# First full version of the bag-of-items two-layer MLP: fp8 one-hot counting, float32r split first layer, fp32 second layer, hand-written semaphores on five engines

A Trainium2 kernel in raw Bass, reviewed for correctness before it was run.

## The reference

~~~python
import numpy as np
import jax
import jax.numpy as jnp
def _softmax(x, axis=-1):
    return jax.nn.softmax(x, axis=axis)
def _gelu(x):
    return jax.nn.gelu(x, approximate=True)
def _silu(x):
    return jax.nn.silu(x)
def _sigmoid(x):
    return jax.nn.sigmoid(x)
def _layernorm(x, axis=-1, eps=1e-05):
    m = jnp.mean(x, axis=axis, keepdims=True)
    v = jnp.var(x, axis=axis, keepdims=True)
    return (x - m) / jnp.sqrt(v + eps)
def _scatter_add(tgt, idx, src, axis=0):
    return tgt.at[idx].add(src)
def _segment_sum(src, seg, n):
    return jax.ops.segment_sum(src, seg, n)
kernel_name = 'mk_rec_standalone_d1_rec_r8_5c6e7b'
def setup_inputs(seed: int=0):
    np.random.seed(seed)
    _w = jnp.asarray
    def _rec_inputs():
        import jax
        import jax.numpy as jnp
        _rk = jax.random.key(seed)
        r_x = jnp.stack([jax.random.randint(jax.random.fold_in(jax.random.fold_in(_rk, 1), 0), (2048,), 8, 4992, jnp.int32), jax.random.randint(jax.random.fold_in(jax.random.fold_in(_rk, 1), 1), (2048,), 138, 40001, jnp.int32), jax.random.randint(jax.random.fold_in(jax.random.fold_in(_rk, 1), 2), (2048,), 9, 39986, jnp.int32), jax.random.randint(jax.random.fold_in(jax.random.fold_in(_rk, 1), 3), (2048,), 140, 39909, jnp.int32), jax.random.randint(jax.random.fold_in(jax.random.fold_in(_rk, 1), 4), (2048,), 46, 39997, jnp.int32), jax.random.randint(jax.random.fold_in(jax.random.fold_in(_rk, 1), 5), (2048,), 73, 39997, jnp.int32), jax.random.randint(jax.random.fold_in(jax.random.fold_in(_rk, 1), 6), (2048,), 49, 39958, jnp.int32), jax.random.randint(jax.random.fold_in(jax.random.fold_in(_rk, 1), 7), (2048,), 4, 39877, jnp.int32), jax.random.randint(jax.random.fold_in(jax.random.fold_in(_rk, 1), 8), (2048,), 36, 39950, jnp.int32), jax.random.randint(jax.random.fold_in(jax.random.fold_in(_rk, 1), 9), (2048,), 10, 39885, jnp.int32), jax.random.randint(jax.random.fold_in(jax.random.fold_in(_rk, 1), 10), (2048,), 24, 39999, jnp.int32), jax.random.randint(jax.random.fold_in(jax.random.fold_in(_rk, 1), 11), (2048,), 47, 39985, jnp.int32), jax.random.randint(jax.random.fold_in(jax.random.fold_in(_rk, 1), 12), (2048,), 60, 39917, jnp.int32), jax.random.randint(jax.random.fold_in(jax.random.fold_in(_rk, 1), 13), (2048,), 60, 39998, jnp.int32), jax.random.randint(jax.random.fold_in(jax.random.fold_in(_rk, 1), 14), (2048,), 14, 39940, jnp.int32), jax.random.randint(jax.random.fold_in(jax.random.fold_in(_rk, 1), 15), (2048,), 71, 39977, jnp.int32), jax.random.randint(jax.random.fold_in(jax.random.fold_in(_rk, 1), 16), (2048,), 103, 39989, jnp.int32), jax.random.randint(jax.random.fold_in(jax.random.fold_in(_rk, 1), 17), (2048,), 2, 39995, jnp.int32), jax.random.randint(jax.random.fold_in(jax.random.fold_in(_rk, 1), 18), (2048,), 94, 39954, jnp.int32), jax.random.randint(jax.random.fold_in(jax.random.fold_in(_rk, 1), 19), (2048,), 70, 39990, jnp.int32), jax.random.randint(jax.random.fold_in(jax.random.fold_in(_rk, 1), 20), (2048,), 27, 39993, jnp.int32), jax.random.randint(jax.random.fold_in(jax.random.fold_in(_rk, 1), 21), (2048,), 0, 39970, jnp.int32), jax.random.randint(jax.random.fold_in(jax.random.fold_in(_rk, 1), 22), (2048,), 94, 40001, jnp.int32), jax.random.randint(jax.random.fold_in(jax.random.fold_in(_rk, 1), 23), (2048,), 17, 39986, jnp.int32), jax.random.randint(jax.random.fold_in(jax.random.fold_in(_rk, 1), 24), (2048,), 38, 39995, jnp.int32), jax.random.randint(jax.random.fold_in(jax.random.fold_in(_rk, 1), 25), (2048,), 7, 40001, jnp.int32), jax.random.randint(jax.random.fold_in(jax.random.fold_in(_rk, 1), 26), (2048,), 18, 39962, jnp.int32), jax.random.randint(jax.random.fold_in(jax.random.fold_in(_rk, 1), 27), (2048,), 20, 39979, jnp.int32), jax.random.randint(jax.random.fold_in(jax.random.fold_in(_rk, 1), 28), (2048,), 11, 4998, jnp.int32), jax.random.randint(jax.random.fold_in(jax.random.fold_in(_rk, 1), 29), (2048,), 49, 39977, jnp.int32), jax.random.randint(jax.random.fold_in(jax.random.fold_in(_rk, 1), 30), (2048,), 3, 4991, jnp.int32), jax.random.randint(jax.random.fold_in(jax.random.fold_in(_rk, 1), 31), (2048,), 12, 39945, jnp.int32), jax.random.randint(jax.random.fold_in(jax.random.fold_in(_rk, 1), 32), (2048,), 47, 4995, jnp.int32), jax.random.randint(jax.random.fold_in(jax.random.fold_in(_rk, 1), 33), (2048,), 14, 39985, jnp.int32), jax.random.randint(jax.random.fold_in(jax.random.fold_in(_rk, 1), 34), (2048,), 165, 39881, jnp.int32), jax.random.randint(jax.random.fold_in(jax.random.fold_in(_rk, 1), 35), (2048,), 73, 39988, jnp.int32), jax.random.randint(jax.random.fold_in(jax.random.fold_in(_rk, 1), 36), (2048,), 22, 39949, jnp.int32), jax.random.randint(jax.random.fold_in(jax.random.fold_in(_rk, 1), 37), (2048,), 22, 39997, jnp.int32), jax.random.randint(jax.random.fold_in(jax.random.fold_in(_rk, 1), 38), (2048,), 15, 39877, jnp.int32), jax.random.randint(jax.random.fold_in(jax.random.fold_in(_rk, 1), 39), (2048,), 1, 39991, jnp.int32), jax.random.randint(jax.random.fold_in(jax.random.fold_in(_rk, 1), 40), (2048,), 70, 39853, jnp.int32), jax.random.randint(jax.random.fold_in(jax.random.fold_in(_rk, 1), 41), (2048,), 11, 4999, jnp.int32), jax.random.randint(jax.random.fold_in(jax.random.fold_in(_rk, 1), 42), (2048,), 164, 39998, jnp.int32), jax.random.randint(jax.random.fold_in(jax.random.fold_in(_rk, 1), 43), (2048,), 67, 39857, jnp.int32), jax.random.randint(jax.random.fold_in(jax.random.fold_in(_rk, 1), 44), (2048,), 7, 39999, jnp.int32), jax.random.randint(jax.random.fold_in(jax.random.fold_in(_rk, 1), 45), (2048,), 61, 39929, jnp.int32), jax.random.randint(jax.random.fold_in(jax.random.fold_in(_rk, 1), 46), (2048,), 0, 39986, jnp.int32), jax.random.randint(jax.random.fold_in(jax.random.fold_in(_rk, 1), 47), (2048,), 15, 4999, jnp.int32), jax.random.randint(jax.random.fold_in(jax.random.fold_in(_rk, 1), 48), (2048,), 80, 4989, jnp.int32), jax.random.randint(jax.random.fold_in(jax.random.fold_in(_rk, 1), 49), (2048,), 69, 39999, jnp.int32), jax.random.randint(jax.random.fold_in(jax.random.fold_in(_rk, 1), 50), (2048,), 113, 39998, jnp.int32), jax.random.randint(jax.random.fold_in(jax.random.fold_in(_rk, 1), 51), (2048,), 110, 39911, jnp.int32), jax.random.randint(jax.random.fold_in(jax.random.fold_in(_rk, 1), 52), (2048,), 36, 39989, jnp.int32), jax.random.randint(jax.random.fold_in(jax.random.fold_in(_rk, 1), 53), (2048,), 24, 39998, jnp.int32), jax.random.randint(jax.random.fold_in(jax.random.fold_in(_rk, 1), 54), (2048,), 25, 39946, jnp.int32), jax.random.randint(jax.random.fold_in(jax.random.fold_in(_rk, 1), 55), (2048,), 50, 40001, jnp.int32), jax.random.randint(jax.random.fold_in(jax.random.fold_in(_rk, 1), 56), (2048,), 42, 39958, jnp.int32), jax.random.randint(jax.random.fold_in(jax.random.fold_in(_rk, 1), 57), (2048,), 45, 39978, jnp.int32), jax.random.randint(jax.random.fold_in(jax.random.fold_in(_rk, 1), 58), (2048,), 49, 39983, jnp.int32), jax.random.randint(jax.random.fold_in(jax.random.fold_in(_rk, 1), 59), (2048,), 28, 39996, jnp.int32), jax.random.randint(jax.random.fold_in(jax.random.fold_in(_rk, 1), 60), (2048,), 30, 5000, jnp.int32), jax.random.randint(jax.random.fold_in(jax.random.fold_in(_rk, 1), 61), (2048,), 28, 39947, jnp.int32), jax.random.randint(jax.random.fold_in(jax.random.fold_in(_rk, 1), 62), (2048,), 24, 39973, jnp.int32), jax.random.randint(jax.random.fold_in(jax.random.fold_in(_rk, 1), 63), (2048,), 5, 39983, jnp.int32), jax.random.randint(jax.random.fold_in(jax.random.fold_in(_rk, 1), 64), (2048,), 12, 39940, jnp.int32), jax.random.randint(jax.random.fold_in(jax.random.fold_in(_rk, 1), 65), (2048,), 72, 39998, jnp.int32), jax.random.randint(jax.random.fold_in(jax.random.fold_in(_rk, 1), 66), (2048,), 10, 39991, jnp.int32), jax.random.randint(jax.random.fold_in(jax.random.fold_in(_rk, 1), 67), (2048,), 5, 4993, jnp.int32), jax.random.randint(jax.random.fold_in(jax.random.fold_in(_rk, 1), 68), (2048,), 3, 39993, jnp.int32), jax.random.randint(jax.random.fold_in(jax.random.fold_in(_rk, 1), 69), (2048,), 9, 39966, jnp.int32), jax.random.randint(jax.random.fold_in(jax.random.fold_in(_rk, 1), 70), (2048,), 35, 39986, jnp.int32), jax.random.randint(jax.random.fold_in(jax.random.fold_in(_rk, 1), 71), (2048,), 0, 39997, jnp.int32), jax.random.randint(jax.random.fold_in(jax.random.fold_in(_rk, 1), 72), (2048,), 10, 39951, jnp.int32), jax.random.randint(jax.random.fold_in(jax.random.fold_in(_rk, 1), 73), (2048,), 3, 4988, jnp.int32), jax.random.randint(jax.random.fold_in(jax.random.fold_in(_rk, 1), 74), (2048,), 13, 39857, jnp.int32), jax.random.randint(jax.random.fold_in(jax.random.fold_in(_rk, 1), 75), (2048,), 40, 39921, jnp.int32), jax.random.randint(jax.random.fold_in(jax.random.fold_in(_rk, 1), 76), (2048,), 17, 39957, jnp.int32), jax.random.randint(jax.random.fold_in(jax.random.fold_in(_rk, 1), 77), (2048,), 19, 39996, jnp.int32), jax.random.randint(jax.random.fold_in(jax.random.fold_in(_rk, 1), 78), (2048,), 32, 4996, jnp.int32), jax.random.randint(jax.random.fold_in(jax.random.fold_in(_rk, 1), 79), (2048,), 32, 39930, jnp.int32), jax.random.randint(jax.random.fold_in(jax.random.fold_in(_rk, 1), 80), (2048,), 78, 39980, jnp.int32), jax.random.randint(jax.random.fold_in(jax.random.fold_in(_rk, 1), 81), (2048,), 7, 39921, jnp.int32), jax.random.randint(jax.random.fold_in(jax.random.fold_in(_rk, 1), 82), (2048,), 39, 39957, jnp.int32), jax.random.randint(jax.random.fold_in(jax.random.fold_in(_rk, 1), 83), (2048,), 29, 39953, jnp.int32), jax.random.randint(jax.random.fold_in(jax.random.fold_in(_rk, 1), 84), (2048,), 2, 39861, jnp.int32), jax.random.randint(jax.random.fold_in(jax.random.fold_in(_rk, 1), 85), (2048,), 33, 39916, jnp.int32), jax.random.randint(jax.random.fold_in(jax.random.fold_in(_rk, 1), 86), (2048,), 76, 39910, jnp.int32), jax.random.randint(jax.random.fold_in(jax.random.fold_in(_rk, 1), 87), (2048,), 9, 39828, jnp.int32), jax.random.randint(jax.random.fold_in(jax.random.fold_in(_rk, 1), 88), (2048,), 74, 4998, jnp.int32), jax.random.randint(jax.random.fold_in(jax.random.fold_in(_rk, 1), 89), (2048,), 30, 4991, jnp.int32), jax.random.randint(jax.random.fold_in(jax.random.fold_in(_rk, 1), 90), (2048,), 82, 39965, jnp.int32), jax.random.randint(jax.random.fold_in(jax.random.fold_in(_rk, 1), 91), (2048,), 19, 39979, jnp.int32), jax.random.randint(jax.random.fold_in(jax.random.fold_in(_rk, 1), 92), (2048,), 17, 39999, jnp.int32), jax.random.randint(jax.random.fold_in(jax.random.fold_in(_rk, 1), 93), (2048,), 5, 39971, jnp.int32), jax.random.randint(jax.random.fold_in(jax.random.fold_in(_rk, 1), 94), (2048,), 39, 39930, jnp.int32), jax.random.randint(jax.random.fold_in(jax.random.fold_in(_rk, 1), 95), (2048,), 10, 40001, jnp.int32), jax.random.randint(jax.random.fold_in(jax.random.fold_in(_rk, 1), 96), (2048,), 77, 39930, jnp.int32), jax.random.randint(jax.random.fold_in(jax.random.fold_in(_rk, 1), 97), (2048,), 88, 39930, jnp.int32), jax.random.randint(jax.random.fold_in(jax.random.fold_in(_rk, 1), 98), (2048,), 0, 39969, jnp.int32), jax.random.randint(jax.random.fold_in(jax.random.fold_in(_rk, 1), 99), (2048,), 3, 39988, jnp.int32)], axis=1)
        return r_x
    r_x = _rec_inputs()
    def _L0_rec_setup():
        import jax, jax.numpy as jnp
        import numpy as np
        B, M, N, D, C = (1024, 100, 5000, 256, 625)
        key = jax.random.key(seed)
        ks = jax.random.split(key, 5)
        x = jax.random.randint(ks[0], (B, M), 0, N + 1)
        s1 = 1.0 / np.sqrt(N).astype(np.float32)
        W1 = jax.random.uniform(ks[1], (D, N), minval=-s1, maxval=s1, dtype=jnp.float32)
        b1 = jax.random.uniform(ks[2], (D,), minval=-s1, maxval=s1, dtype=jnp.float32)
        s2 = 1.0 / np.sqrt(D).astype(np.float32)
        W2 = jax.random.uniform(ks[3], (C, D), minval=-s2, maxval=s2, dtype=jnp.float32)
        b2 = jax.random.uniform(ks[4], (C,), minval=-s2, maxval=s2, dtype=jnp.float32)
        return {'x': x, 'W1': W1, 'b1': b1, 'W2': W2, 'b2': b2}
    _L0_rec_all = _L0_rec_setup()
    _L0_rec_in = {k: v for k, v in _L0_rec_all.items() if k in ('W1', 'b1', 'W2', 'b2')}
    del _L0_rec_all
    return {'r_x': r_x, 'L0_rec_W1': _L0_rec_in['W1'], 'L0_rec_b1': _L0_rec_in['b1'], 'L0_rec_W2': _L0_rec_in['W2'], 'L0_rec_b2': _L0_rec_in['b2']}
def reference(r_x, L0_rec_W1, L0_rec_b1, L0_rec_W2, L0_rec_b2):
    import jax
    import jax.numpy as jnp
    def _L0_rec_ref(x, W1, b1, W2, b2):
        import jax, jax.numpy as jnp
        import numpy as np
        B, M, N, D, C = (1024, 100, 5000, 256, 625)
        b, n = (x.shape[0], W1.shape[1])
        bipr = jnp.zeros((b, n + 1), jnp.float32)
        bipr = bipr.at[jnp.arange(b)[:, None], x].set(1.0)
        bipr = bipr[:, :-1]
        h = bipr @ W1.T + b1
        return h @ W2.T + b2
    y = _L0_rec_ref(r_x, L0_rec_W1, L0_rec_b1, L0_rec_W2, L0_rec_b2)
    return y
_drawn_inputs = setup_inputs
def setup_inputs(seed=0):
    import zlib
    import numpy as np
    out = dict(_drawn_inputs(seed))
    spreads = {}
    factors = {}
    for name, (base, spread) in spreads.items():
        noise = np.random.default_rng([zlib.crc32(name.encode()), seed]).standard_normal(out[name].shape)
        drawn = base * np.exp(spread * noise) if base else spread * noise
        out[name] = jnp.asarray(drawn.astype(out[name].dtype))
    for name, factor in factors.items():
        out[name] = (out[name] * factor).astype(out[name].dtype)
    return out
~~~

## The kernel

A first version; none has passed the check yet.

The kernel turns each row's 100 indices into fp8 one-hot bytes packed in int32 words, counts them with small matmuls into PSUM, and takes the sign so that repeated items count once. The first layer multiplies these 0/1 hits by W1 split into a high and a low float32r part, which keeps fp32-like accuracy at the faster matmul rate. W1 streams in through three staging slots while the first row tiles are already being encoded. The second layer runs in fp32 after a PE transpose, and all stages overlap across row tiles with double buffers and counting semaphores.

~~~python
import concourse.bass as bass
from concourse import mybir
from contextlib import ExitStack
def bag_mlp_kernel(nc: bass.Bass, x_t: bass.AP, w1_t: bass.AP, b1: bass.AP, w2_t: bass.AP, b2: bass.AP,
                   out: bass.AP):
    fp32, f32r = mybir.dt.float32, mybir.dt.float32r
    i32, fp8 = mybir.dt.int32, mybir.dt.float8e4
    ALU = mybir.AluOpType
    ACT = mybir.ActivationFunctionType
    P = 128
    M, ROWS = x_t.shape
    N, D = w1_t.shape
    C = w2_t.shape[1]
    NT = ROWS // P
    KT = -(-N // P)
    TAIL = N - (KT - 1) * P
    DC = D // P
    DROPPED = N
    ONE_BITS = 0x42600000
    STEP_BITS = 0x0C000000
    LO_WORDS = P // 4
    HI_WORDS = KT // 4
    WORDS = LO_WORDS + HI_WORDS
    GROUPS = 8
    GR = P // GROUPS
    CW = 64
    KG = KT // GROUPS
    WCH = KG
    NWCH = KT // WCH
    STAGES = 3
    CS = [0, (C + 1) // 2, C]
    HT_COL = 320
    ctx = ExitStack()
    with ctx:
        def sb(name, shape, dt):
            return ctx.enter_context(nc.sbuf_tensor(name, shape, dt))
        def sem(name):
            return ctx.enter_context(nc.semaphore(name))
        w1_parts = sb("w1_parts", [P, KT, 2, D], f32r)
        w1_stage = sb("w1_stage", [P, STAGES, WCH, D], fp32)
        hits = sb("hits", [P, 2, KT, P], f32r)
        onehot = sb("onehot", [P, 2, P, WORDS], i32)
        x_sb = sb("x_sb", [P, ROWS], i32)
        x_clamped = sb("x_clamped", [P, P], i32)
        x_wrap = sb("x_wrap", [P, P], i32)
        x_index = sb("x_index", [P, P], i32)
        lo_key = sb("lo_key", [P, P], i32)
        hi_key = sb("hi_key", [P, P], i32)
        lo_bits = sb("lo_bits", [P, P], i32)
        hi_bits = sb("hi_bits", [P, P], i32)
        w2_sb = sb("w2_sb", [P, DC, C], fp32)
        b1_sb = sb("b1_sb", [P, DC], fp32)
        b2_sb = sb("b2_sb", [P, C], fp32)
        ident = sb("ident", [P, P], fp32)
        h_high = sb("h_high", [P, D], fp32)
        h_sb = sb("h_sb", [P, D], fp32)
        ht_sb = sb("ht_sb", [P, DC, P], fp32)
        y_sb = sb("y_sb", [P, 2, C], fp32)
        counts = ctx.enter_context(nc.psum_tensor("counts", [P, 2, GR, CW], fp32))
        h_ps = ctx.enter_context(nc.psum_tensor("h_ps", [P, 2, 2 * D], fp32))
        y_ps = ctx.enter_context(nc.psum_tensor("y_ps", [P, 2, 512], fp32))
        x_landed = [sem("x_first_landed"), sem("x_rest_landed")]
        w_landed = [sem(f"w_landed{s}") for s in range(STAGES)]
        tail_zeroed = sem("tail_zeroed")
        small_landed = sem("small_landed")
        ident_made = sem("ident_made")
        w_high = sem("w_high")
        w_ready = sem("w_ready")
        prep = sem("prep")
        onehot_ready = sem("onehot_ready")
        counted = sem("counted")
        hit_ready = sem("hit_ready")
        first_done = sem("first_done")
        high_copied = sem("high_copied")
        h_ready = sem("h_ready")
        ht_done = sem("ht_done")
        ht_ready = sem("ht_ready")
        y_done = sem("y_done")
        y_ready = sem("y_ready")
        stored = [sem("stored0"), sem("stored1")]
        onehot8 = onehot[:, :, :, :].bitcast(fp8)
        block = ctx.enter_context(nc.Block())
        @block.sync
        def _(sp):
            sp.dma_start(x_sb[0:M, 0:P], x_t[:, 0:P]).then_inc(x_landed[0], 16)
            for c in range(NWCH):
                s = c % STAGES
                if c >= STAGES:
                    sp.wait_ge(w_ready, c - STAGES + 1)
                k0 = c * WCH
                full = WCH if c < NWCH - 1 else WCH - 1
                src = w1_t[k0 * P:(k0 + full) * P, :].rearrange("(k p) d -> p k d", p=P)
                sp.dma_start(w1_stage[:, s, 0:full, :], src).then_inc(w_landed[s], 16)
                if c == NWCH - 1:
                    sp.wait_ge(tail_zeroed, 1)
                    sp.dma_start(w1_stage[0:TAIL, s, full, :], w1_t[(KT - 1) * P:N, :]).then_inc(w_landed[s], 16)
                if c == 0:
                    sp.dma_start(x_sb[0:M, P:ROWS], x_t[:, P:ROWS]).then_inc(x_landed[1], 16)
            sp.dma_start(w2_sb[:, :, :], w2_t.rearrange("(c p) n -> p c n", p=P)).then_inc(small_landed, 16)
            sp.dma_start(b1_sb[:, :], b1).then_inc(small_landed, 16)
            sp.dma_start(b2_sb[:, :], b2.rearrange("(a n) -> a n", a=1).broadcast_to([P, C])).then_inc(small_landed, 16)
            with sp.Fori(0, NT // 2) as i:
                for s in range(2):
                    sp.wait_ge(y_ready, 2 * i + s + 1)
                    sp.dma_start(out[bass.ds((2 * i + s) * P, P), :], y_sb[:, s, :]).then_inc(stored[s], 16)
            for s in range(2):
                sp.wait_ge(stored[s], 16 * (NT // 2))
        @block.gpsimd
        def _(pool):
            nc.gpsimd.memset(ident[:, :], 0.0).then_inc(ident_made, 1)
            pool.wait_ge(ident_made, 1)
            nc.gpsimd.affine_select(out=ident[:, :], in_=ident[:, :], compare_op=ALU.not_equal, fill=1.0,
                                    base=0, pattern=[[-1, P]], channel_multiplier=1).then_inc(ident_made, 1)
            pool.wait_ge(w_ready, NWCH - STAGES)
            nc.gpsimd.memset(w1_stage[:, (NWCH - 1) % STAGES, WCH - 1, :], 0.0).then_inc(tail_zeroed, 1)
        def w_arrived(eng, c):
            eng.wait_ge(w_landed[c % STAGES], 16 * (c // STAGES + 1 + (c == NWCH - 1)))
        @block.scalar
        def _(act):
            def split_high(c):
                w_arrived(act, c)
                nc.scalar.activation(w1_parts[:, c * WCH:(c + 1) * WCH, 0, :], w1_stage[:, c % STAGES, :, :],
                                     ACT.Copy).then_inc(w_high, 1)
            def make_hits(t, par, g):
                act.wait_ge(counted, t * GROUPS + g + 1)
                nc.scalar.activation(hits[:, par, :, g * GR:(g + 1) * GR],
                                     counts[:, g % 2, :, 0:KT].rearrange("p r k -> p k r"),
                                     ACT.Sign).then_inc(hit_ready, 1)
            def copy_high(t, par):
                act.wait_ge(first_done, t + 1)
                act.wait_ge(h_ready, t)
                nc.scalar.activation(h_high[:, :], h_ps[:, par, 0:D], ACT.Copy).then_inc(high_copied, 1)
            def add_b1(t):
                act.wait_ge(ht_done, t + 1)
                for c in range(DC):
                    nc.scalar.activation(ht_sb[:, c, :], y_ps[:, c, HT_COL:HT_COL + P], ACT.Identity,
                                         bias=b1_sb[:, c:c + 1]).then_inc(ht_ready, 1)
            def tile(t, par, first=False, last=False):
                for g in range(GROUPS):
                    if first:
                        split_high(g)
                    if g == 0 and not last:
                        if not first:
                            act.wait_ge(first_done, t)
                    if g == 0 and not first:
                        copy_high(t - 1, 1 - par)
                    if not last:
                        make_hits(t + 1, 1 - par, g)
                    if g == 2 and not first:
                        add_b1(t - 1)
            act.wait_ge(small_landed, 48)
            for g in range(GROUPS):
                make_hits(0, 0, g)
            tile(0, 0, first=True)
            with act.Fori(0, (NT - 2) // 2) as i:
                tile(2 * i + 1, 1)
                tile(2 * i + 2, 0)
            tile(NT - 1, (NT - 1) % 2, last=True)
            copy_high(NT - 1, (NT - 1) % 2)
            add_b1(NT - 1)
        @block.vector
        def _(dve):
            steps = 9
            def keys(t):
                n = [0]
                def step(ins):
                    n[0] += 1
                    ins.then_inc(prep, 1)
                def sofar():
                    dve.wait_ge(prep, steps * t + n[0])
                sl = x_sb[0:M, bass.ds(t * P, P)]
                step(nc.vector.tensor_scalar(x_clamped[0:M, :], sl, -8192.0, 8191.0, ALU.max, ALU.min))
                sofar()
                step(nc.vector.tensor_scalar(x_wrap[0:M, :], x_clamped[0:M, :], 0.0, float(DROPPED + 1),
                                             ALU.is_lt, ALU.mult))
                sofar()
                step(nc.vector.tensor_tensor(x_index[0:M, :], x_clamped[0:M, :], x_wrap[0:M, :], ALU.add))
                sofar()
                step(nc.vector.tensor_scalar(lo_bits[0:M, :], x_index[0:M, :], 26, STEP_BITS,
                                             ALU.logical_shift_left, ALU.bitwise_and))
                step(nc.vector.tensor_scalar(hi_bits[0:M, :], x_index[0:M, :], 19, STEP_BITS,
                                             ALU.logical_shift_left, ALU.bitwise_and))
                step(nc.vector.tensor_scalar(lo_key[0:M, :], x_index[0:M, :], P - 4, None, ALU.bitwise_and))
                step(nc.vector.tensor_scalar(hi_key[0:M, :], x_index[0:M, :], -4 * P, None, ALU.bitwise_and))
                sofar()
                step(nc.vector.tensor_scalar(lo_bits[0:M, :], lo_bits[0:M, :], ONE_BITS, None, ALU.bitwise_or))
                step(nc.vector.tensor_scalar(hi_bits[0:M, :], hi_bits[0:M, :], ONE_BITS, None, ALU.bitwise_or))
                sofar()
                assert n[0] == steps
            def encode(t, par, before=None):
                keys(t)
                if before is not None:
                    dve.wait_ge(counted, before)
                for w in range(WORDS):
                    lo = w < LO_WORDS
                    key, bits = (lo_key, lo_bits) if lo else (hi_key, hi_bits)
                    value = 4 * w if lo else 4 * P * (w - LO_WORDS)
                    last = nc.vector.scalar_tensor_tensor(onehot[0:M, par, :, w], key[0:M, :], float(value),
                                                          bits[0:M, :].bitcast(fp32), ALU.is_equal, ALU.mult)
                last.then_inc(onehot_ready, 1)
            def split_low(c):
                w_arrived(dve, c)
                dve.wait_ge(w_high, c + 1)
                nc.vector.tensor_tensor(w1_parts[:, c * WCH:(c + 1) * WCH, 1, :], w1_stage[:, c % STAGES, :, :],
                                        w1_parts[:, c * WCH:(c + 1) * WCH, 0, :].bitcast(fp32),
                                        ALU.subtract).then_inc(w_ready, 1)
            def add_parts(t, par):
                dve.wait_ge(high_copied, t + 1)
                dve.wait_ge(ht_done, t)
                nc.vector.tensor_tensor(h_sb[:, :], h_ps[:, par, D:2 * D], h_high[:, :], ALU.add).then_inc(h_ready, 1)
            def add_b2(t, par, stores=None):
                dve.wait_ge(y_done, t + 1)
                if stores is not None:
                    dve.wait_ge(stored[par], stores)
                for c in range(2):
                    last = nc.vector.tensor_tensor(y_sb[:, par, CS[c]:CS[c + 1]], y_ps[:, c, 0:CS[c + 1] - CS[c]],
                                                   b2_sb[:, CS[c]:CS[c + 1]], ALU.add)
                last.then_inc(y_ready, 1)
            dve.wait_ge(x_landed[0], 16)
            encode(0, 0)
            dve.wait_ge(x_landed[1], 16)
            encode(1, 1)
            for c in range(NWCH):
                split_low(c)
            dve.wait_ge(small_landed, 48)
            encode(2, 0, before=GROUPS)
            add_parts(0, 0)
            encode(3, 1, before=2 * GROUPS)
            add_b2(0, 0)
            add_parts(1, 1)
            encode(4, 0, before=3 * GROUPS)
            add_b2(1, 1)
            with dve.Fori(1, (NT - 4) // 2) as i:
                for par, t in ((0, 2 * i), (1, 2 * i + 1)):
                    add_parts(t, par)
                    encode(t + 3, 1 - par, before=(t + 2) * GROUPS)
                    add_b2(t, par, stores=16 * i)
            for t in range(NT - 4, NT):
                add_parts(t, t % 2)
                if t + 3 < NT:
                    encode(t + 3, 1 - t % 2, before=(t + 2) * GROUPS)
                add_b2(t, t % 2, stores=16 * (t // 2))
        @block.tensor
        def _(pe):
            def count(t, par, g, free=None):
                if g == 0:
                    pe.wait_ge(onehot_ready, t + 1)
                if free is not None:
                    pe.wait_ge(hit_ready, free)
                for r in range(GR):
                    row = g * GR + r
                    last = nc.tensor.matmul(counts[:, g % 2, r, 0:KT], onehot8[0:M, par, row, 0:P],
                                            onehot8[0:M, par, row, P:P + KT], start=True, stop=True)
                last.then_inc(counted, 1)
            def first_layer(t, par, g):
                for k in range(g * KG, (g + 1) * KG):
                    last = nc.tensor.matmul(h_ps[:, par, :], hits[:, par, k, :],
                                            w1_parts[:, k, :, :].rearrange("p a d -> p (a d)"),
                                            start=(k == 0), stop=(k == KT - 1))
                if g == GROUPS - 1:
                    last.then_inc(first_done, 1)
            def transposes(t):
                pe.wait_ge(h_ready, t + 1)
                if not isinstance(t, int) or t > 0:
                    pe.wait_ge(y_ready, t)
                for c in range(DC):
                    last = nc.tensor.transpose(y_ps[:, c, HT_COL:HT_COL + P], h_sb[:, c * P:(c + 1) * P], ident[:, :])
                last.then_inc(ht_done, 1)
            def second_layer(t):
                pe.wait_ge(ht_ready, DC * (t + 1))
                for b in range(2):
                    for c in range(DC):
                        last = nc.tensor.matmul(y_ps[:, b, 0:CS[b + 1] - CS[b]], ht_sb[:, c, :],
                                                w2_sb[:, c, CS[b]:CS[b + 1]], start=(c == 0), stop=(c == DC - 1))
                last.then_inc(y_done, 1)
            def tile(t, par, first=False, last=False):
                for g in range(GROUPS):
                    if not last:
                        count(t + 1, 1 - par, g, free=(t + 1) * GROUPS + g - 1)
                    if g == 0:
                        pe.wait_ge(hit_ready, (t + 1) * GROUPS)
                        if not first:
                            pe.wait_ge(h_ready, t - 1)
                    if first:
                        pe.wait_ge(w_ready, g + 1)
                    first_layer(t, par, g)
                    if not first:
                        if g == 2:
                            transposes(t - 1)
                        if g == 4:
                            second_layer(t - 1)
            for g in range(GROUPS):
                count(0, 0, g, free=(g - 1) if g >= 2 else None)
            pe.wait_ge(ident_made, 2)
            tile(0, 0, first=True)
            with pe.Fori(0, (NT - 2) // 2) as i:
                tile(2 * i + 1, 1)
                tile(2 * i + 2, 0)
            tile(NT - 1, (NT - 1) % 2, last=True)
            transposes(NT - 1)
            second_layer(NT - 1)
def kernel(r_x, L0_rec_W1, L0_rec_b1, L0_rec_W2, L0_rec_b2):
    import numpy as np
    import concourse.bacc as bacc
    from concourse import mybir as mb
    from concourse.bass_utils import run_bass_kernel_spmd
    arrays = {
        "x_t": np.ascontiguousarray(np.asarray(r_x).T),
        "w1_t": np.ascontiguousarray(np.asarray(L0_rec_W1).T),
        "b1": np.ascontiguousarray(np.asarray(L0_rec_b1).reshape(-1, 128).T),
        "w2_t": np.ascontiguousarray(np.asarray(L0_rec_W2).T),
        "b2": np.ascontiguousarray(L0_rec_b2),
    }
    rows, width = arrays["x_t"].shape[1], arrays["w2_t"].shape[1]
    nc = bacc.Bacc("TRN2", target_bir_lowering=False, num_devices=1)
    args = [nc.dram_tensor(name, a.shape, mb.dt.from_np(a.dtype), kind="ExternalInput").ap()
            for name, a in arrays.items()]
    out = nc.dram_tensor("y", (rows, width), mb.dt.float32, kind="ExternalOutput").ap()
    bag_mlp_kernel(nc, *args, out)
    return run_bass_kernel_spmd(nc, [arrays], core_ids=[0]).results[0]["y"]
~~~

## The check

The check is the build for the chip, then a run in the instruction-level simulator with its race detector on. The run must end, and the outputs must be finite and agree with the reference within bounds. The ways it can end:

A. it passes
B. a data race: two accesses to the same memory (SBUF, PSUM or DRAM) that nothing orders, a PSUM bank conflict among them
C. a semaphore race: a wait that different increments can meet, or an increment or clear that is not ordered with a wait and can change what the wait sees
D. deadlock or hang: instructions wait on each other for ever, whether the build finds the cycle, the simulator stops, or the run times out
E. NaN or inf turns up in an output or on the way
F. wrong values: finite, but they differ from the reference by more than the check allows
G. a read of memory that was never written or still holds another tile's data, or an access out of bounds
H. the build refuses the kernel: no space, an operand or instruction that the hardware rules do not allow, or a check of the builder such as low-precision accumulation
I. the chip stops the program with an error

## The review, before the run

Sizes: NT=16, KT=40, TAIL=8, WORDS=42, KG=WCH=5, NWCH=8, STAGES=3.

**Start-up order (least trust).** Several queues feed one another here.
- SP issues chunks 0, 1 and 2. At c=3 it executes `sp.wait_ge(w_ready, c - STAGES + 1)`, which needs `w_ready` ≥ 1.
- `w_ready` is raised only by `split_low` on the vector engine. Before that, `split_low(0)` executes `dve.wait_ge(w_high, c + 1)`, which needs `w_high` ≥ 1.
- `w_high` is raised only by `split_high` on the scalar engine. Its first call is inside `tile(0, 0, first=True)`.
- Before that call the scalar queue executes `act.wait_ge(small_landed, 48)`.
- `small_landed` is raised only by the w2, b1 and b2 loads. SP issues those after the whole chunk loop, so they sit behind the wait at c=3.

The cycle is SP → vector → scalar → SP, and no other increment can break it. With NWCH=8 and STAGES=3 the SP wait is certainly reached, and `small_landed` is still 0 at that point. The wait would be harmless if all eight chunks fitted in the stages, or if the small loads came first.

The other queues stop as well. The tensor engine counts groups 0 and 1 of tile 0, then waits for `hit_ready` ≥ 1 at g=2, because `make_hits(0, 0, 0)` is behind the same scalar wait. GpSimd waits for `w_ready` ≥ 5.

**Before that point.** `encode(0)` and `encode(1)` write different halves of `onehot`. Dependent vector steps in `keys` are separated by `sofar()`, nine increments per tile. The first two count groups use separate bank pairs. No race or unwritten read appears before the stop.

**Staging counts.** `w_landed[1]` receives 16, 32, 48 and then 64 with the tail load, and `w_arrived(7)` waits for 64. The tail memset waits for `w_ready` ≥ 5, when chunk 4 has left stage 1. The tail load follows `tail_zeroed`. Safe.

**Steady state.**
- `onehot` reuse: `encode(t + 3)` waits for `counted` ≥ 8(t+2), so tile t+1 has been consumed.
- `counts` reuse: `free=(t + 1) * GROUPS + g - 1` covers the group two earlier.
- `hits` reuse: the scalar engine waits for `first_done` ≥ t before overwriting the other half.
- `h_ps`: the vector read follows `high_copied`; the tensor engine waits for `h_ready` ≥ t-1 before writing the bank again.
- `y_ps`: the transposes share banks with y but wait for `y_ready` ≥ t. The second layer waits for `ht_ready`, so a start flag that clears bits loses nothing still needed.
- `y_sb`: `stores=16 * i` matches one store in flight per semaphore, and the final waits of 128 are right.
- Loops: vector trips i=1..5 cover t=2..11, with 12..15 peeled; scalar and tensor cover tiles 1..14 in seven trips. Counts agree.

**Space.** SBUF comes to about 209,100 bytes per partition, against the roughly 208 KiB (212,992 bytes) that the Trainium skill's "SBUF — State Buffer" page gives as usable. It is tight but fits. PSUM takes 4+2+2 = 8 banks. A count matmul writes 40 columns at a 64-column pitch and stays inside one bank.

**Numerics.** `0x42600000` is 56.0, whose integer 0x38 is fp8 1.0. Setting bits 26 and 27 multiplies by 256 up to three times; the largest, 0x38000000, is exact and fits int32. Indices 5000..5119 meet zeroed W1 rows. Larger ones, clamped at 8191, match no high word, like the reference's dropped indices. Sign makes duplicates 1. The high/low split keeps accuracy.

**Build.** Mixed int32/fp32 operands in `scalar_tensor_tensor`, integer immediates and float32r outputs look acceptable. A refusal there is the main alternative.

Chances: A 1%, B 2%, C 1%, D 91%, E 0.5%, F 1%, G 0.5%, H 2.5%, I 0.5%.

Forecast: D

## The result

The version deadlocked.

~~~text
DeadlockException: Deadlock detected!
simulate(): machine quiescent with 42 timeline(s) still parked — deadlock:
  core 0 I-111: parked on SemWait { wait: SyncWait { sync_type: semaphore, id: 109, ant_name: Some("w_ready"), wait_mode: sem_ge_imm, wait_value: Some(5), wait_reg: None }, receive_overhead_ns: 35 }
  core 0 I-115: parked on SemWait { wait: SyncWait { sync_type: semaphore, id: 106, ant_name: Some("small_landed"), wait_mode: sem_ge_imm, wait_value: Some(48), wait_reg: None }, receive_overhead_ns: 4 }
  core 0 I-1682: parked on DeviceAcquire { device: Engine { engine: Pool, component: WAIT_STAGE }, role: OTHER, parts: DeviceParts { mask: 65535, mode: 0 } }
  core 0 I-390: parked on SemWait { wait: SyncWait { sync_type: semaphore, id: 108, ant_name: Some("w_high"), wait_mode: sem_ge_imm, wait_value: Some(1), wait_reg: None }, receive_overhead_ns: 7 }
  core 0 I-392: parked on DeviceAcquire { device: Engine { engine: DVE, component: WAIT_STAGE }, role: OTHER, parts: DeviceParts { mask: 65535, mode: 0 } }
  core 0 I-58: parked on SemWait { wait: SyncWait { sync_type: semaphore, id: 109, ant_name: Some("w_ready"), wait_mode: sem_ge_imm, wait_value: Some(1), wait_reg: None }, receive_overhead_ns: 0 }
  core 0 I-904: parked on DeviceAcquire { device: Engine { engine: PE, component: WAIT_STAGE }, role: OTHER, parts: DeviceParts { mask: 65535, mode: 0 } }
  core 0 I-904: parked on SemWait { wait: SyncWait { sync_type: semaphore, id: 113, ant_name: Some("hit_ready"), wait_mode: sem_ge_imm, wait_value: Some(1), wait_reg: None }, receive_overhead_ns: 29 }
  core 0 I-905: parked on DeviceAcquire { device: Engine { engine: PE, component: WAIT_STAGE }, role: OTHER, parts: DeviceParts { mask: 65535, mode: 0 } }
  core 0 I-906: parked on DeviceAcquire { device: Engine { engine: PE, component: WAIT_STAGE }, role: OTHER, parts: DeviceParts { mask: 65535, mode: 0 } }
  core 0 I-907: parked on DeviceAcquire { device: Engine { engine: PE, component: WAIT_STAGE }, role: OTHER, parts: DeviceParts { mask: 65535, mode: 0 } }
  core 0 I-908: parked on DeviceAcquire { device: Engine { engine: PE, component: WAIT_STAGE }, role: OTHER, parts: DeviceParts { mask: 65535, mode: 0 } }
  core 0 I-909: parked on DeviceAcquire { device: Engine { engine: PE, component: WAIT_STAGE }, role: OTHER, parts: DeviceParts { mask: 65535, mode: 0 } }
  core 0 I-910: parked on DeviceAcquire { device: Engine { engine: PE, component: WAIT_STAGE }, role: OTHER, parts: DeviceParts { mask: 65535, mode: 0 } }
[cut]
~~~

## The repair

A later version passed the same check. Against the failing version:

~~~diff
--- before.py
+++ after.py
@@ -96,9 +96,10 @@
                     sp.dma_start(w1_stage[0:TAIL, s, full, :], w1_t[(KT - 1) * P:N, :]).then_inc(w_landed[s], 16)
                 if c == 0:
                     sp.dma_start(x_sb[0:M, P:ROWS], x_t[:, P:ROWS]).then_inc(x_landed[1], 16)
-            sp.dma_start(w2_sb[:, :, :], w2_t.rearrange("(c p) n -> p c n", p=P)).then_inc(small_landed, 16)
-            sp.dma_start(b1_sb[:, :], b1).then_inc(small_landed, 16)
-            sp.dma_start(b2_sb[:, :], b2.rearrange("(a n) -> a n", a=1).broadcast_to([P, C])).then_inc(small_landed, 16)
+                if c == STAGES - 1:
+                    sp.dma_start(w2_sb[:, :, :], w2_t.rearrange("(c p) n -> p c n", p=P)).then_inc(small_landed, 16)
+                    sp.dma_start(b1_sb[:, :], b1).then_inc(small_landed, 16)
+                    sp.dma_start(b2_sb[:, :], b2.rearrange("(a n) -> a n", a=1).broadcast_to([P, C])).then_inc(small_landed, 16)
             with sp.Fori(0, NT // 2) as i:
                 for s in range(2):
                     sp.wait_ge(y_ready, 2 * i + s + 1)
@@ -146,12 +147,12 @@
                         copy_high(t - 1, 1 - par)
                     if not last:
                         make_hits(t + 1, 1 - par, g)
-                    if g == 2 and not first:
+                    if g == 4 and not first:
                         add_b1(t - 1)
-            act.wait_ge(small_landed, 48)
             for g in range(GROUPS):
                 make_hits(0, 0, g)
             tile(0, 0, first=True)
+            act.wait_ge(small_landed, 48)
             with act.Fori(0, (NT - 2) // 2) as i:
                 tile(2 * i + 1, 1)
                 tile(2 * i + 2, 0)
@@ -174,7 +175,8 @@
                 step(nc.vector.tensor_scalar(x_wrap[0:M, :], x_clamped[0:M, :], 0.0, float(DROPPED + 1),
                                              ALU.is_lt, ALU.mult))
                 sofar()
-                step(nc.vector.tensor_tensor(x_index[0:M, :], x_clamped[0:M, :], x_wrap[0:M, :], ALU.add))
+                step(nc.vector.scalar_tensor_tensor(x_index[0:M, :], x_clamped[0:M, :], 0.0, x_wrap[0:M, :],
+                                                    ALU.add, ALU.add))
                 sofar()
                 step(nc.vector.tensor_scalar(lo_bits[0:M, :], x_index[0:M, :], 26, STEP_BITS,
                                              ALU.logical_shift_left, ALU.bitwise_and))
@@ -242,17 +244,13 @@
                 add_b2(t, t % 2, stores=16 * (t // 2))
         @block.tensor
         def _(pe):
-            def count(t, par, g, free=None):
-                if g == 0:
-                    pe.wait_ge(onehot_ready, t + 1)
-                if free is not None:
-                    pe.wait_ge(hit_ready, free)
+            def count(par, g):
                 for r in range(GR):
                     row = g * GR + r
                     last = nc.tensor.matmul(counts[:, g % 2, r, 0:KT], onehot8[0:M, par, row, 0:P],
                                             onehot8[0:M, par, row, P:P + KT], start=True, stop=True)
                 last.then_inc(counted, 1)
-            def first_layer(t, par, g):
+            def first_layer(par, g):
                 for k in range(g * KG, (g + 1) * KG):
                     last = nc.tensor.matmul(h_ps[:, par, :], hits[:, par, k, :],
                                             w1_parts[:, k, :, :].rearrange("p a d -> p (a d)"),
@@ -275,22 +273,29 @@
                 last.then_inc(y_done, 1)
             def tile(t, par, first=False, last=False):
                 for g in range(GROUPS):
-                    if not last:
-                        count(t + 1, 1 - par, g, free=(t + 1) * GROUPS + g - 1)
                     if g == 0:
                         pe.wait_ge(hit_ready, (t + 1) * GROUPS)
+                        if not last:
+                            pe.wait_ge(onehot_ready, t + 2)
                         if not first:
                             pe.wait_ge(h_ready, t - 1)
+                    elif g >= 2 and not last:
+                        pe.wait_ge(hit_ready, (t + 1) * GROUPS + g - 1)
                     if first:
                         pe.wait_ge(w_ready, g + 1)
-                    first_layer(t, par, g)
+                    first_layer(par, g)
+                    if not last:
+                        count(1 - par, g)
                     if not first:
-                        if g == 2:
+                        if g == 3:
                             transposes(t - 1)
-                        if g == 4:
+                        if g == GROUPS - 1:
                             second_layer(t - 1)
+            pe.wait_ge(onehot_ready, 1)
             for g in range(GROUPS):
-                count(0, 0, g, free=(g - 1) if g >= 2 else None)
+                if g >= 2:
+                    pe.wait_ge(hit_ready, g - 1)
+                count(0, g)
             pe.wait_ge(ident_made, 2)
             tile(0, 0, first=True)
             with pe.Fori(0, (NT - 2) // 2) as i:
~~~

## Which parts matter

Each of these was run through the same check:

- only the part of the repair at lines 99 to 101 (from `sp.dma_start(w2_sb[:, :, :], w2_t.rearrange("(c p) n -> p c n", p=P)).`) of the failing version: passed the check
- only the part of the repair at lines 149 to 151 (from `if g == 2 and not first:`) of the failing version: passed the check
- only the part of the repair at lines 155 to 155 (from `with act.Fori(0, (NT - 2) // 2) as i:`) of the failing version: deadlocked, as before
- only the part of the repair at lines 177 to 177 (from `step(nc.vector.tensor_tensor(x_index[0:M, :], x_clamped[0:M, :], x_wra`) of the failing version: deadlocked, as before

## Why

The fault is a cycle through three engine queues, each in program order.

- **Sync queue.** In the chunk loop, `sp.wait_ge(w_ready, c - STAGES + 1)` comes first. The three loads that raise `small_landed` come after the whole loop.
- **Scalar queue.** `act.wait_ge(small_landed, 48)` comes first. `make_hits(0, 0, g)` follows, then `tile(0, 0, first=True)`, whose `split_high(g)` calls are the only source of `w_high`.
- **Vector queue.** In `split_low(c)`, `dve.wait_ge(w_high, c + 1)` comes after the wait for the chunk itself in `w_arrived(dve, c)`. The subtract that raises `w_ready` follows.

With 40 row blocks of W1 in chunks of five, NWCH is 8, while STAGES is 3. The sync queue issues chunks 0, 1 and 2 and, at c=3, waits for `w_ready` ≥ 1. The vector engine encodes tiles 0 and 1, enters `split_low(0)` and waits for `w_high` ≥ 1. The scalar engine waits for `small_landed` ≥ 48 before it has done any `split_high`. The loads it needs sit behind the sync queue's wait, so the circle closes.

The message shows all three links: I-58 on `w_ready` ≥ 1, I-390 on `w_high` ≥ 1 and I-115 on `small_landed` ≥ 48.

Two further waits are victims.

- I-904 wants `hit_ready` ≥ 1. That value fits `count(0, 0, g, free=(g - 1) ...)` at g=2, which waits for the hits of group 0, and the scalar engine has not made them.
- I-111 wants `w_ready` ≥ 5. That fits `pool.wait_ge(w_ready, NWCH - STAGES)`, which is 8 − 3.

Two parts of the repair each break the cycle alone.

- **Lines 99 to 101** move the small loads into the chunk loop under `if c == STAGES - 1:`. They are issued at c=2, before the first `w_ready` wait at c=3, so `small_landed` no longer depends on `w_ready`. This part alone passed.
- **Lines 149 to 151** take `act.wait_ge(small_landed, 48)` out of its early place. The scalar engine can then reach `split_high(0)`, `w_high` rises, and the sync loop runs to its end. This part alone passed, with no scalar wait on `small_landed` left at all.

Both are cures. In the second run `b1_sb` is still protected: the vector engine's own `dve.wait_ge(small_landed, 48)` precedes `add_parts(0, 0)`. That raises `h_ready`, which `transposes` awaits before raising `ht_done`, which `add_b1` awaits. `w2_sb` is covered by the same chain through `ht_ready`. The race detector accepted that run.

The same part also changes `if g == 2 and not first:` to `g == 4`. No run separates the two edits. By the code, that line is skipped while `first` is true, so it cannot affect a cycle in which the scalar queue stops ahead of `tile(0, 0, first=True)`.

The wait added before `act.Fori` deadlocked alone, because the early wait was still there. The `tensor_tensor` to `scalar_tensor_tensor` change also deadlocked alone, and the run of lines 99 to 101 passed without it.

The tensor-engine reordering (`count`, `first_layer`, `transposes`, `second_layer`) was not run alone. Since lines 99 to 101 passed without it, the check does not need it. What those edits gain, in speed for instance, no run shows. The list of parked timelines is cut, but the printed entries already hold the whole cycle.

## On a chip

Yes: the three waits are in the program itself, and no increment outside the cycle can meet them, so the kernel should hang on a chip until the execute times out. This rests on the code and on the Trainium skill's "Debugging Trainium Hangs" page, which names an unsatisfiable set of semaphore waits as a cause of a kernel hang; it was not run on a chip.

## The review in hindsight

The forecast of D was right, and for the right cause. The deciding step was to ask, for each wait on the path from the sync queue's wait at c=3, which queue raises the semaphore and what stands ahead of the raising instruction. The review found that the small loads "sit behind the wait at c=3" and followed that wait through `w_high` to the scalar engine's early `small_landed` wait. Putting in NWCH=8 and STAGES=3 showed that the sync wait is really reached.

It also foretold both victims with their values, `hit_ready` ≥ 1 at g=2 and `w_ready` ≥ 5, and both are in the message. Its remark that the wait would be harmless "if the small loads came first" names the kind of move that passed alone.

The steady-state orderings that it accepted agree with the run of lines 99 to 101, which passed with the original compute code unchanged. The build refusal that it kept as the main alternative did not occur.

## What to carry to other kernels

When a load loop waits for its staging slots to be freed, every load placed after the loop in the same queue depends on the consumers of those slots. Check that no consumer waits, directly or through another engine, for such a later load before it frees a slot that the loop needs. Starting with the first blocking wait in each engine's queue, find the instruction that raises its semaphore, list the waits ahead of that instruction, and follow each of them until its path ends at something unconditional or closes on itself; then go on to the queue's later waits. Adding a later, correct wait does not help while the early one remains, as the run with only the new wait before `act.Fori` showed.
